# A change to a kernel

A Trainium2 kernel in Tile for eight cores. Each change is traced through the code before it is run; then its result is given, and at the end why.

## The inputs

From the reference program:

~~~python
kernel_name = 'mk_prb_d1_jaxref_r8_56cd9b'
~~~

The reference program's inputs, by name, type and shape, before any split over the cores:

~~~text
L0_attn_query: bfloat16 [16, 512, 128]
L0_attn_W_qkv: bfloat16 [384, 128]
L0_attn_b_qkv: bfloat16 [384]
L0_attn_W_out: bfloat16 [128, 128]
L0_attn_b_out: bfloat16 [128]
L0_attn_quantum_weights: bfloat16 [4, 8, 8]
L0_attn_photonic_phases: bfloat16 [16, 128]
L0_attn_entanglement_gates: bfloat16 [3, 8, 4]
L0_attn_superposition_logits: bfloat16 [4]
L0_ffn_Wg: bfloat16 [128, 8]
L0_ffn_W1: bfloat16 [8, 128, 512]
L0_ffn_b1: bfloat16 [8, 512]
L0_ffn_W2: bfloat16 [8, 512, 128]
L0_ffn_b2: bfloat16 [8, 128]
~~~

## The kernel

This version passes the check below.

~~~python
import math
import concourse.bass as bass
import concourse.tile as tile
from concourse import mybir
from concourse.libnrt import PhysicalAddress, get_dma_mask_from_physical, logical_to_physical_core_id
from concourse.masks import make_identity
F32 = mybir.dt.float32
BF16 = mybir.dt.bfloat16
U16 = mybir.dt.uint16
I32 = mybir.dt.int32
AF = mybir.ActivationFunctionType
OP = mybir.AluOpType
AX = mybir.AxisListType
PI = math.pi
def input_shard_spec():
    return {"L0_attn_query": (("core_a", "core_b", "hbm"), None, None)}
def kernel(tc: tile.TileContext, ins: dict, outs: list) -> None:
    nc = tc.nc
    v, s, g, t, sy = nc.vector, nc.scalar, nc.gpsimd, nc.tensor, nc.sync
    ins = {k: h[:] for k, h in ins.items()}
    x = ins["L0_attn_query"].flatten_outer_dims()
    out = outs[0][:].flatten_outer_dims()
    with (
        tc.tile_pool(name="con", bufs=1) as con,
        tc.tile_pool(name="wk", bufs=2) as wk,
        tc.tile_pool(name="hp", bufs=3, space=bass.MemoryType.PSUM) as hp,
        tc.tile_pool(name="fp", bufs=1, space=bass.MemoryType.PSUM) as fp,
        tc.tile_pool(name="ap", bufs=4, space=bass.MemoryType.PSUM) as ap,
    ):
        def C(shape, dt, name, tag=None):
            return con.tile(shape, dt, name=name, tag=tag or name)
        idf = C([128, 128], F32, "idf")
        make_identity(nc, idf[:])
        idb = C([128, 128], BF16, "idb")
        v.tensor_copy(idb[:], idf[:])
        xr = C([128, 8, 128], BF16, "xr")
        xv = x.rearrange("(r q) c -> r q c", q=8)
        for k in range(4):
            (sy if k % 2 == 0 else s).dma_start(out=xr[k * 32:k * 32 + 32], in_=xv[k * 32:k * 32 + 32])
        gt = C([128, 3, 8, 4], BF16, "gt")
        sy.dma_start(out=gt[:].rearrange("p a b c -> p (a b c)"),
                     in_=ins["L0_attn_entanglement_gates"].rearrange("a b c -> (a b c)").partition_broadcast(128))
        qwt = C([128, 4, 64], BF16, "qwt")
        sy.dma_start(out=qwt[:].rearrange("p a b -> p (a b)"),
                     in_=ins["L0_attn_quantum_weights"].rearrange("a b c -> (a b c)").partition_broadcast(128))
        ph = C([128, 1], BF16, "ph")
        pp = ins["L0_attn_photonic_phases"]
        sy.dma_start(out=ph[:], in_=bass.AP(pp.tensor, pp.offset, [[0, 8], [129, 16], [1, 1]]))
        wqkv = C([128, 3, 128], BF16, "wqkv")
        sy.dma_start(out=wqkv[:], in_=ins["L0_attn_W_qkv"].rearrange("(k p) c -> p k c", p=128))
        bq = C([1, 384], BF16, "bq")
        sy.dma_start(out=bq[:], in_=ins["L0_attn_b_qkv"].unsqueeze(0))
        wg16 = C([128, 8], BF16, "wg16")
        sy.dma_start(out=wg16[:], in_=ins["L0_ffn_Wg"])
        b1 = C([8, 512], BF16, "b1")
        sy.dma_start(out=b1[:], in_=ins["L0_ffn_b1"])
        b2 = C([9, 128], BF16, "b2")
        sy.dma_start(out=b2[0:8], in_=ins["L0_ffn_b2"])
        sy.dma_start(out=b2[8:9], in_=ins["L0_attn_b_out"].unsqueeze(0))
        sl = C([128, 4], BF16, "sl")
        sy.dma_start(out=sl[:], in_=ins["L0_attn_superposition_logits"].partition_broadcast(128))
        wout = C([128, 128], BF16, "wout")
        sy.dma_start(out=wout[:], in_=ins["L0_attn_W_out"])
        w1 = C([128, 8, 512], BF16, "w1")
        w1d = ins["L0_ffn_W1"].rearrange("e c h -> c e h")
        w2 = C([128, 8, 4, 128], BF16, "w2")
        w2d = ins["L0_ffn_W2"].rearrange("e (p b) c -> p e b c", b=4)
        for e in range(0, 8, 2):
            sy.dma_start(out=w1[:, e:e + 2, :], in_=w1d[:, e:e + 2, :])
            sy.dma_start(out=w2[:, e:e + 2], in_=w2d[:, e:e + 2])
        z0 = C([128, 1], F32, "z0")
        v.memset(z0[:], 0.0)
        z1 = C([128, 1], F32, "z1")
        s.activation(z1[:], z0[:], AF.Sqrt)
        eps = C([128, 1], F32, "eps")
        v.memset(eps[:], 1e-5)
        ones = C([128, 128], BF16, "ones")
        g.memset(ones[:], 1.0)
        mg = C([128, 4], F32, "mg")
        v.tensor_reduce(out=mg[:], in_=idf[:].rearrange("p (a g d) -> p g a d", a=2, g=4), axis=AX.XY, op=OP.add)
        mq = C([128, 8], F32, "mq")
        v.tensor_reduce(out=mq[:], in_=idf[:].rearrange("p (h q j) -> p q h j", h=2, q=8), axis=AX.XY, op=OP.add)
        md = C([128, 2], F32, "md")
        v.tensor_reduce(out=md[:], in_=idf[:].rearrange("p (a b d) -> p b a d", a=4, b=2), axis=AX.XY, op=OP.add)
        def rsqrt(dst, a, n, its=2):
            yy = wk.tile([128, n], F32, name="yy", tag="yy%d" % n, bufs=1)
            v.tensor_scalar(dst.bitcast(I32), a.bitcast(I32), 1, None, OP.logical_shift_right)
            v.tensor_scalar(dst.bitcast(I32), dst.bitcast(I32), -1.0, 1597463007.0, OP.mult, OP.add)
            for _ in range(its):
                v.tensor_tensor(yy[:], dst, dst, OP.mult)
                v.scalar_tensor_tensor(yy[:], yy[:], -0.5, a, OP.mult, OP.mult)
                v.scalar_tensor_tensor(dst, yy[:], 1.5, dst, OP.add, OP.mult)
        st = C([128, 8, 6], F32, "st")
        mv = C([128, 8, 2], F32, "mv")
        for b in range(8):
            v.bn_stats(st[:, b, :], xr[:, b, :])
        for b in range(8):
            v.bn_aggr(mv[:, b, :], st[:, b, :])
        rstd = C([128, 8], F32, "rstd")
        ve = C([128, 8], F32, "ve")
        s.activation(ve[:], mv[:, :, 1], AF.Sqrt, bias=eps[:])
        v.reciprocal(rstd[:], ve[:])
        nmr = C([128, 8], F32, "nmr")
        v.scalar_tensor_tensor(nmr[:], mv[:, :, 0], -1.0, rstd[:], OP.mult, OP.mult)
        xn = C([128, 8, 128], F32, "xn")
        for b in range(8):
            if b % 2 == 0:
                v.tensor_scalar(xn[:, b, :], xr[:, b, :], mv[:, b, 0:1], rstd[:, b:b + 1], OP.subtract, OP.mult)
            else:
                lni = s.activation(xn[:, b, :], xr[:, b, :], AF.Identity, bias=nmr[:, b:b + 1], scale=rstd[:, b:b + 1])
        wqkT = C([128, 256], BF16, "wqkT")
        wvT = C([128, 128], F32, "wvT")
        wps = ap.tile([128, 3, 128], BF16, name="wps", tag="a")
        for k in range(3):
            t.transpose(wps[:, k, :], wqkv[:, k, :], idb[:])
        s.copy(wqkT[:], wps[:, 0:2, :].rearrange("p a b -> p (a b)"))
        s.copy(wvT[:], wps[:, 2, :])
        wg = C([128, 8], F32, "wg")
        v.tensor_copy(wg[:], wg16[:])
        b1p = hp.tile([128, 42], BF16, name="b1p", tag="h")
        b1r = b1[:].rearrange("e (p b) -> e b p", b=4)
        for hb in range(4):
            t.transpose(b1p[:, hb * 8:hb * 8 + 8], b1r[:, hb, :], idb[0:8, 0:8])
        t.transpose(b1p[:, 32:41], b2[:], idb[0:9, 0:9])
        b1t = C([128, 41], F32, "b1t")
        v.tensor_copy(b1t[:], b1p[:, 0:41])
        b2t = C([128, 8], F32, "b2t")
        v.tensor_scalar(b2t[:], b1t[:, 32:40], b1t[:, 40:41], None, OP.add)
        xT32 = C([128, 1024], F32, "xT32")
        xT16 = C([128, 1024], BF16, "xT16")
        xg32 = xT32[:].rearrange("c (p g) -> c g p", g=8)
        xg16 = xT16[:].rearrange("c (p g) -> c g p", g=8)
        for hh in range(2):
            xp = ap.tile([128, 4, 128], F32, name="xp", tag="a")
            for b in range(4):
                t.transpose(xp[:, b, :], xn[:, hh * 4 + b, :], idf[:])
            xci = s.copy(xT16[:, hh * 512:hh * 512 + 512], xp[:].rearrange("p a b -> p (a b)"))
            v.tensor_copy(xT32[:, hh * 512:hh * 512 + 512], xp[:].rearrange("p a b -> p (a b)"))
        ang = C([128, 91], F32, "ang")
        phf = C([128, 1], F32, "phf")
        v.tensor_copy(phf[:], ph[:])
        hp2 = C([128, 3, 7], F32, "hp2")
        v.tensor_scalar_mul(hp2[:], gt[:, :, 0:7, 1], 0.5)
        ht2 = C([128, 3, 7], F32, "ht2")
        v.tensor_scalar_mul(ht2[:], gt[:, :, 0:7, 0], 0.5)
        dl = C([128, 2, 6], F32, "dl")
        v.tensor_tensor(dl[:], hp2[:, 0:2, 1:7], hp2[:, 1:3, 0:6], OP.subtract)
        for c in range(2):
            ph_c = -c * PI / 2
            v.tensor_scalar(ang[:, c * 7:c * 7 + 7], hp2[:, 0, :], -1.0, ph_c, OP.mult, OP.add)
            a7 = ang[:, 14:18].rearrange("p (k c) -> p k c", c=2)
            v.tensor_scalar(a7[:, :, c], hp2[:, 1:3, 6], -1.0, ph_c, OP.mult, OP.add)
            v.memset(ang[:, 18 + c:19 + c], ph_c)
            ad = ang[:, 20:44].rearrange("p (k c h) -> p k c h", k=2, c=2)
            v.tensor_scalar_add(ad[:, :, c, :], dl[:], ph_c)
            al = ang[:, 44:86].rearrange("p (c k i) -> p c k i", c=2, k=3)
            v.tensor_scalar_add(al[:, c], ht2[:], -(1 - 2 * c) * PI / 4)
        v.tensor_scalar(ang[:, 0:20], ang[:, 0:20], phf[:], None, OP.add)
        v.tensor_scalar_mul(ang[:, 86:87], phf[:], 2.0)
        v.tensor_scalar_add(ang[:, 87:91], qwt[:, :, 0], -PI / 2)
        rr = C([128, 91], F32, "rr")
        v.tensor_scalar_add(ang[:], ang[:], PI / 2)
        MG = 12582912.0
        v.tensor_scalar(rr[:], ang[:], 1.0 / (2 * PI), MG, OP.mult, OP.add)
        v.tensor_scalar_add(rr[:], rr[:], -MG)
        v.scalar_tensor_tensor(ang[:], rr[:], -2 * PI, ang[:], OP.mult, OP.add)
        PIF = 3.1415925
        v.tensor_scalar(ang[:], ang[:], PIF, -PIF, OP.min, OP.max)
        T = C([128, 91], F32, "T")
        with tc.issue_after(xci.ins):
            sin = s.activation(T[:], ang[:], AF.Sin)
        lam = C([128, 2, 3, 7], F32, "lam")
        v.tensor_scalar(lam[:].rearrange("p a b c -> p (a b c)"), T[:, 44:86], math.sqrt(2.0), -1.0, OP.mult, OP.add)
        le0 = C([128, 2, 7], F32, "le0")
        v.tensor_tensor(le0[:], lam[:, :, 0, :], T[:, 0:14].rearrange("p (c i) -> p c i", c=2), OP.mult)
        Td = T[:, 20:44].rearrange("p (k c h) -> p k c h", k=2, c=2)
        nsd = C([128, 2, 6], F32, "nsd")
        v.tensor_scalar_mul(nsd[:], Td[:, :, 1, :], -1.0)
        kap = C([128, 4], F32, "kap")
        v.tensor_tensor(kap[:], T[:, 87:91], T[:, 87:91], OP.mult)
        v.tensor_scalar(kap[:], kap[:], -0.0225, 0.0625, OP.mult, OP.add)
        lc = C([128, 4, 6], F32, "lc")
        for j, (c, co) in enumerate(((0, Td[:, 0, 0]), (1, Td[:, 0, 1]), (0, nsd[:, 0]), (1, Td[:, 0, 0]))):
            v.tensor_tensor(lc[:, j], co, lam[:, c, 1, 0:6], OP.mult)
        l7 = C([128, 2], F32, "l7")
        v.tensor_tensor(l7[:], lam[:, :, 1, 6], T[:, 14:16], OP.mult)
        dg = C([128, 46, 128], BF16, "dg", "qbd")
        def diag(h):
            cols = [Td[:, 0, 0, h:h + 1], Td[:, 0, 1, h:h + 1], nsd[:, 0, h:h + 1]] + [lc[:, j, h:h + 1] for j in range(4)]
            for j, col in enumerate(cols):
                g.tensor_scalar(dg[:, j * 6 + h, :], idb[:], col, 1.0, OP.mult, OP.mult)
        for h in range(5):
            diag(h)
        P2 = C([128, 2, 64], BF16, "P2")
        for c in range(2):
            v.tensor_tensor(P2[:, c], idb[:, 0:64], idb[:, 64:128], OP.add)
        cf = C([128, 27, 2], F32, "cf")
        v.tensor_copy(cf[:, 0:6, :].rearrange("p h c -> p c h"), Td[:, 1])
        v.tensor_copy(cf[:, 6:12, 0], nsd[:, 1])
        v.tensor_copy(cf[:, 6:12, 1], Td[:, 1, 0])
        v.tensor_copy(cf[:, 12:14, :], T[:, 16:20].rearrange("p (k c) -> p k c", c=2))
        for m in (0, 6):
            v.tensor_tensor(cf[:, 14 + m:20 + m, :].rearrange("p h c -> p c h"), cf[:, m:m + 6, :].rearrange("p h c -> p c h"),
                            lam[:, :, 2, 0:6], OP.mult)
        v.tensor_tensor(cf[:, 26, :], cf[:, 12, :], lam[:, :, 2, 6], OP.mult)
        rt = C([128, 27, 128], BF16, "rt", "D9")
        rt4 = rt[:].rearrange("p m (c x) -> p m c x", c=2)
        def regroup(eng, m0, m1):
            eng.tensor_tensor(rt4[:, m0:m1], P2[:].unsqueeze(1).to_broadcast([128, m1 - m0, 2, 64]),
                              cf[:, m0:m1, :].unsqueeze(3).to_broadcast([128, m1 - m0, 2, 64]), OP.mult)
        swp = C([128, 128], BF16, "swp")
        v.tensor_copy(swp[:, 0:64], idb[:, 64:128])
        v.tensor_scalar_mul(swp[:, 64:128], idb[:, 0:64], -1.0)
        qk16 = C([128, 16, 8, 16], BF16, "qk16", "Q4")
        sq = C([128, 8, 256], F32, "sq", "S16")
        ss = C([128, 8, 16], F32, "ss")
        nr = C([128, 8, 16], F32, "nr")
        pjs = []
        for pr in range(4):
            pj = ap.tile([128, 2, 256], F32, name="pj", tag="a")
            pjs.append(pj)
            t.matmul(pj[:], ones[0:1], bq[:, 0:256].unsqueeze(1).to_broadcast([1, 2, 256]), start=True, stop=False)
            for bb in range(2):
                ssm = t.matmul(pj[:, bb, :], xg16[:, pr * 2 + bb], wqkT[:], start=False, stop=(bb == 1))
            s.activation(sq[:, pr * 2:pr * 2 + 2, :], pj[:], AF.Square)
            ssr = v.tensor_reduce(out=ss[:, pr * 2:pr * 2 + 2, :],
                            in_=sq[:, pr * 2:pr * 2 + 2, :].rearrange("p b (h d) -> p b h d", d=16), axis=AX.X, op=OP.add)
        tmp = C([128, 8, 1024], BF16, "tmp")
        gate, last, pe_gate, gate_d, done = [sin], [sin], [ssm], [ssr], [None]
        units = [(0, 512, e) for e in range(8)] + [(512, 512, e) for e in range(7)]
        units += [(m0, 256, 7) for m0 in (512, 768)]
        def experts():
            def second(m0, w, e, hT):
                fo = fp.tile([128, 512], F32, name="fo", tag="f")
                for hb in range(4):
                    t.matmul(fo[:, 0:w], w2[:, e, hb, :], hT[:, hb, 0:w], start=(hb == 0), stop=(hb == 3))
                with tc.issue_after(gate_d[0].ins):
                    done[0] = v.scalar_tensor_tensor(tmp[:, e, m0:m0 + w], fo[:, 0:w], b2t[:, e:e + 1], cwB[:, e, m0:m0 + w], OP.add, OP.mult)
            prev = None
            for m0, w, e in units:
                w1r = w1[:, e, :].rearrange("c (p b) -> c b p", b=4)
                hT = wk.tile([128, 4, 512], BF16, name="hT", bufs=3)
                with tc.issue_after(gate[0].ins), tc.issue_after(pe_gate[0].ins):
                    for hb in range(4):
                        hps = hp.tile([128, 512], F32, name="hps", tag="h")
                        t.matmul(hps[:, 0:w], w1r[:, hb, :], xT16[:, m0:m0 + w], start=True, stop=True)
                        last[0] = s.activation(hT[:, hb, 0:w], hps[:, 0:w], AF.Gelu, bias=b1t[:, hb * 8 + e:hb * 8 + e + 1])
                yield
                if prev:
                    second(*prev)
                prev = (m0, w, e, hT)
                yield
            second(*prev)
        ffn = experts()
        def pump(n=1):
            for _ in range(int(2 * n)):
                next(ffn, None)
        pump()
        gps = fp.tile([128, 8, 8], F32, name="gps", tag="f")
        for q in range(8):
            t.matmul(gps[:, q, :], xT32[:, q * 128:q * 128 + 128], wg[:], start=True, stop=True)
        vn = C([128, 8, 128], F32, "vn")
        sqv = C([128, 8, 128], F32, "sqv")
        ssv = C([128, 8, 8], F32, "ssv")
        nrv = C([128, 8, 8], F32, "nrv")
        def project_v(hh):
            pv = hp.tile([128, 4, 128], F32, name="pv", tag="h")
            t.matmul(pv[:], ones[0:1], bq[:, 256:384].unsqueeze(1).to_broadcast([1, 4, 128]), start=True, stop=False)
            for b in range(4):
                t.matmul(pv[:, b, :], xg32[:, hh * 4 + b], wvT[:], start=False, stop=(b == 3))
            s.copy(vn[:, hh * 4:hh * 4 + 4, :], pv[:])
            s.activation(sqv[:, hh * 4:hh * 4 + 4, :], pv[:], AF.Square)
        project_v(0)
        ssf = ss[:].rearrange("p a b -> p (a b)")
        v.tensor_scalar_max(ssf, ssf, 1e-24)
        rsqrt(nr[:].rearrange("p a b -> p (a b)"), ssf, 128)
        for pr in range(4):
            qkm = v.tensor_tensor(qk16[:, :, pr * 2:pr * 2 + 2, :].rearrange("p h b d -> p b h d"),
                            pjs[pr][:].rearrange("p b (h d) -> p b h d", d=16),
                            nr[:, pr * 2:pr * 2 + 2, :].unsqueeze(3).to_broadcast([128, 2, 16, 16]), OP.mult)
        X = C([128, 8, 2, 128], BF16, "X", "xn")
        X2 = C([128, 7, 256], BF16, "X2")
        for hh in range(2):
            xp2 = ap.tile([128, 4, 2, 128], BF16, name="xp2", tag="a")
            for h4 in range(4):
                h = hh * 4 + h4
                for w in range(2):
                    xpi = t.transpose(xp2[:, h4, w, :], qk16[:, w * 8 + h].rearrange("p g d -> p (g d)"), idb[:])
            xi = v.tensor_copy(X[:, hh * 4:hh * 4 + 4], xp2[:])
            n = 4 - hh
            x2i = s.activation(X2[:, hh * 4:hh * 4 + n, :], xp2[:, 0:n].rearrange("p a b c -> p a (b c)"), AF.Square)
        gate[0], pe_gate[0] = x2i, xpi
        with tc.issue_after(xi.ins):
            gs = C([128, 8, 8], F32, "gs")
            v.tensor_copy(gs[:], gps[:])
            m1 = C([128, 8], F32, "m1")
            m2 = C([128, 8], F32, "m2")
            v.tensor_reduce(out=m1[:], in_=gs[:], axis=AX.X, op=OP.max)
            eq = C([128, 8, 8], F32, "eq")
            v.tensor_tensor(eq[:], gs[:], m1[:].unsqueeze(2).to_broadcast([128, 8, 8]), OP.is_equal)
            v.scalar_tensor_tensor(gs[:], eq[:], -1e30, gs[:], OP.mult, OP.add)
            v.tensor_reduce(out=m2[:], in_=gs[:], axis=AX.X, op=OP.max)
            eq2 = C([128, 8, 8], F32, "eq2")
            v.tensor_tensor(eq2[:], gs[:], m2[:].unsqueeze(2).to_broadcast([128, 8, 8]), OP.is_equal)
            v.tensor_tensor(m1[:], m1[:], m2[:], OP.subtract)
            s.activation(m1[:], m1[:], AF.Tanh, scale=0.5)
            v.tensor_scalar(m1[:], m1[:], 0.5, 0.5, OP.mult, OP.add)
            v.tensor_scalar(m2[:], m1[:], -1.0, 1.0, OP.mult, OP.add)
            cw = C([128, 8, 8], F32, "cw")
            cwq = cw[:].rearrange("p e q -> p q e")
            v.tensor_tensor(eq[:], eq[:], m1[:].unsqueeze(2).to_broadcast([128, 8, 8]), OP.mult)
            v.tensor_tensor(eq2[:], eq2[:], m2[:].unsqueeze(2).to_broadcast([128, 8, 8]), OP.mult)
            cwi = v.tensor_tensor(cwq, eq[:], eq2[:], OP.add)
            cwp = fp.tile([64, 128], F32, name="cwp", tag="f")
            t.transpose(cwp[:], cw[:].rearrange("p e q -> p (e q)"), idf[:])
            cwT = C([64, 128], BF16, "cwT")
            s.copy(cwT[:], cwp[:])
            cwd = tc.dram_tile([64, 128], BF16, name="cwd")
            sy.dma_start(out=cwd[:, :], in_=cwT[:])
            cwB = C([128, 8, 1024], BF16, "cwB", "S16")
            for e in range(0, 8, 2):
                sy.dma_start(out=cwB[:, e:e + 2].rearrange("p e m -> p (e m)"),
                             in_=cwd[e * 8:e * 8 + 16, :].rearrange("a b -> (a b)").partition_broadcast(128))
        with tc.issue_after(xpi.ins), tc.issue_after(x2i.ins):
            project_v(1)
        pump(2)
        Y3 = C([128, 3, 2, 8, 128], BF16, "Y3")
        Xf = X[:].rearrange("p h w q -> p h (w q)")
        groups = ((0, 4), (4, 7))
        def group_tiles(name, n):
            return [wk.tile([128, n, h1 - h0, 256], BF16, name="%s%d" % (name, gi), bufs=1) for gi, (h0, h1) in enumerate(groups)]
        F = group_tiles("F", 2)
        Y = wk.tile([128, 2, 7, 256], BF16, name="Y")
        for gi, (h0, h1) in enumerate(groups):
            for c in range(2):
                for i in range(h0, h1):
                    fi = (v, g)[c].tensor_scalar(F[gi][:, c, i - h0, :], X2[:, i, :], le0[:, c, i:i + 1],
                                            T[:, c * 7 + i:c * 7 + i + 1], OP.mult, OP.add)
            for c in range(2):
                y0i = v.tensor_tensor(Y[:, c, h0:h1], F[gi][:, c], Xf[:, h0 + 1:h1 + 1, :], OP.mult)
        with tc.issue_after(y0i.ins):
            for hh in range(2):
                v.tensor_reduce(out=ssv[:, hh * 4:hh * 4 + 4, :],
                                in_=sqv[:, hh * 4:hh * 4 + 4, :].rearrange("p b (h d) -> p b h d", d=16), axis=AX.X, op=OP.add)
            ssvf = ssv[:].rearrange("p a b -> p (a b)")
            v.tensor_scalar_max(ssvf, ssvf, 1e-24)
            rsqrt(nrv[:].rearrange("p a b -> p (a b)"), ssvf, 64)
        sg = C([128, 8, 16], F32, "sg")
        vs = C([128, 8, 8, 16], BF16, "vs")
        with tc.issue_after(fi.ins):
            diag(5)
            for c in range(2):
                g.tensor_scalar(dg[:, 42 + c, :], idb[:], T[:, 14 + c:15 + c], 1.0, OP.mult, OP.mult)
                g.tensor_scalar(dg[:, 44 + c, :], idb[:], l7[:, c:c + 1], 1.0, OP.mult, OP.mult)
            regroup(g, 0, 27)
        for k in range(2):
            S2 = group_tiles("S2", 2)
            F = group_tiles("F", 2)
            ct = group_tiles("ct", 1)
            for gi, h0, h1 in ((0, 0, 2), (0, 2, 4), (1, 4, 7)):
                o = gi * 4
                s.activation(S2[gi][:, :, h0 - o:h1 - o, :].rearrange("p c h n -> p c (h n)"),
                             Y[:, :, h0:h1, :].rearrange("p c h n -> p c (h n)"), AF.Square)
                cth = ct[gi][:, 0, h0 - o:h1 - o]
                v.tensor_tensor(cth, S2[gi][:, 0, h0 - o:h1 - o], S2[gi][:, 1, h0 - o:h1 - o], OP.add)
                n = min(h1, 6) - h0
                for c in range(2):
                    v.tensor_tensor(F[gi][:, c, h0 - o:h0 - o + n], cth[:, 0:n], Y[:, c, h0 + 1:h0 + n + 1, :], OP.mult)
                if h1 == 7:
                    v.tensor_tensor(F[gi][:, 0, 2, :], cth[:, 2], Xf[:, 7, :], OP.mult)
            if k == 1:
                for hh in range(2):
                    b4 = slice(hh * 4, hh * 4 + 4)
                    with tc.issue_after(fi.ins):
                        g.tensor_tensor(vn[:, b4].rearrange("p b (h d) -> p b h d", d=16),
                                        vn[:, b4].rearrange("p b (h d) -> p b h d", d=16),
                                        nrv[:, b4].unsqueeze(3).to_broadcast([128, 4, 8, 16]), OP.mult)
                    v.tensor_reduce(out=sg[:, b4], in_=vn[:, b4].rearrange("p b (h d) -> p b d h", d=16), axis=AX.X, op=OP.add)
                    v.tensor_scalar(sg[:, b4], sg[:, b4], 0.0, 2.0, OP.is_ge, OP.mult)
                    v.tensor_scalar_add(sg[:, b4], sg[:, b4], -1.0)
                    g.tensor_tensor(vs[:, :, b4].rearrange("p h g d -> p g h d"),
                                    vn[:, b4].rearrange("p g (h d) -> p g h d", d=16),
                                    sg[:, b4].unsqueeze(2).to_broadcast([128, 4, 8, 16]), OP.mult)
            Yn = wk.tile([128, 2, 7, 256], BF16, name="Y") if k == 0 else None
            pump()
            if k == 0:
                for h in range(7):
                    z = ap.tile([128, 2, 256], F32, name="z", tag="a")
                    for c in range(2):
                        if h == 6:
                            mm = [(42 + c, Xf[:, 7, :]), (44 + c, F[1][:, 0, 2, :])]
                        else:
                            Fh = F[h // 4][:, :, h % 4, :]
                            mm = [(c * 6 + h, Y[:, 0, h + 1, :]), ((12, 0)[c] + h, Y[:, 1, h + 1, :]),
                                  (18 + c * 6 + h, Fh[:, 0]), (30 + c * 6 + h, Fh[:, 1])]
                        for j, (m, rhs) in enumerate(mm):
                            t.matmul(z[:, c, :], dg[:, m, :], rhs, start=(j == 0), stop=(j == len(mm) - 1))
                    (v.tensor_copy, s.copy)[h % 2](Yn[:, :, h, :], z[:])
                qbd = C([128, 2, 4, 8, 128], BF16, "qbd")
            else:
                def transpose_v():
                    VL = C([128, 8, 2, 8, 8], BF16, "VL")
                    vp = ap.tile([128, 8, 128], BF16, name="vp", tag="a")
                    for h in range(8):
                        t.transpose(vp[:, h, :], vs[:, h].rearrange("p g d -> p (g d)"), idb[:])
                    vpr = vp[:].rearrange("p j (q x hf) -> p hf x q j", q=8, hf=2)
                    for hf in range(2):
                        s.copy(VL[:, :, hf], vpr[:, hf])
                    VT = C([128, 8, 128], BF16, "VT", "Q4")
                    vp2 = ap.tile([128, 8, 128], BF16, name="vp2", tag="a")
                    for k in range(8):
                        t.transpose(vp2[:, k, :], VL[:, k].rearrange("p a b c -> p (a b c)"), idb[:])
                    v.tensor_copy(VT[:], vp2[:])
                    Vb = C([128, 64, 8, 16], BF16, "Vb")
                    for q in range(8):
                        g.tensor_scalar(Vb[:, :, q, :], VT[:].rearrange("p a (b d) -> p (a b) d", d=16), mq[:, q:q + 1], 1.0,
                                        OP.mult, OP.mult)
                    return Vb
                for h0 in (0, 2, 4, 6):
                    gi, o = h0 // 4, h0 % 4
                    zs = [ap.tile([128, 2, 2, 128], F32, name="z", tag="a") for gh in range(2)]
                    for i in range(2):
                        h = h0 + i
                        if h == 7:
                            mm = [(13, Xf[:, 7, :])]
                        elif h == 6:
                            mm = [(12, Xf[:, 7, :]), (26, F[gi][:, 0, 2, :])]
                        else:
                            mm = [(c * 6 + h, Y[:, c, h + 1, :]) for c in range(2)]
                            mm += [(14 + c * 6 + h, F[gi][:, c, o + i, :]) for c in range(2)]
                        for j, (m, rhs) in enumerate(mm):
                            for gh in range(2):
                                lo = slice(gh * 64, gh * 64 + 64)
                                t.matmul(zs[gh][:, i].rearrange("p w q -> p (w q)"), rt[lo, m, :], rhs[lo],
                                         start=(j == 0), stop=(j == len(mm) - 1))
                    for gh in range(2):
                        (s.copy, v.tensor_copy)[gh](Y3[:, 0:2, gh, h0:h0 + 2, :].rearrange("p w h q -> p h w q"), zs[gh][:])
                    if h0 == 4:
                        Vb = transpose_v()
                    if o == 2:
                        hs = slice(h0 - 2, h0 + 2)
                        for gh in range(2):
                            kp = ap.tile([128, 512], F32, name="kp", tag="a")
                            t.matmul(kp[:], swp[:], Y3[:, 1, gh, hs, :], start=True, stop=True)
                            s.copy(Y3[:, 2, gh, hs, :], kp[:].rearrange("p (h q) -> p h q", h=4))
                        for g4 in (3, 0, 1, 2):
                            if g4 == 3 and h0 == 2:
                                g.tensor_scalar(qbd[:, :, g4, hs], Y3[:, 0, :, hs, :], mg[:, g4:g4 + 1], 1.0, OP.mult, OP.mult)
                            else:
                                v.tensor_scalar(qbd[:, :, g4, hs], Y3[:, 0, :, hs, :], mg[:, g4:g4 + 1], None, OP.mult)
            Y = Yn
            if k == 1:
                pump(2)
        wor = C([128, 8, 128], BF16, "wor")
        wor8 = C([128, 8, 8, 16], BF16, "wor8")
        v.tensor_copy(wor8[:], wout[:].rearrange("o (i d) -> o i d", d=16).unsqueeze(2).to_broadcast([128, 8, 8, 16]))
        for hh in range(2):
            wops = ap.tile([128, 4, 128], F32, name="wops", tag="a")
            for i4 in range(4):
                i = hh * 4 + i4
                t.matmul(wops[:, i4, :], wor8[:, i].rearrange("o q d -> o (q d)"), idb[:], start=True, stop=True)
            v.tensor_scalar(wor[:, hh * 4:hh * 4 + 4], wops[:], T[:, 86:87], None, OP.mult)
        slm = C([128, 1], F32, "slm")
        v.tensor_reduce(out=slm[:], in_=sl[:], axis=AX.X, op=OP.max)
        sup = C([128, 4], F32, "sup")
        v.tensor_scalar(sup[:], sl[:], slm[:], None, OP.subtract)
        e6 = C([128, 4], F32, "e6")
        sm = C([128, 1], F32, "sm")
        e12 = C([128, 1], F32, "e12")
        v.memset(e12[:], 1e-12)
        def shifted(sb):
            sqs = sqss[sb]
            A = wk.tile([128, 32, 8], F32, name="A", bufs=2)
            sqv = sqs[:].rearrange("p g a b c -> p (g a) b c")
            v.tensor_tensor(A[:], sqv[:, :, 0, :], sqv[:, :, 1, :], OP.add)
            mx = wk.tile([128, 32], F32, name="mx", bufs=2)
            v.tensor_reduce(out=mx[:], in_=A[:], axis=AX.X, op=OP.max)
            return A, v.tensor_tensor(A[:], A[:], mx[:].unsqueeze(2).to_broadcast([128, 32, 8]), OP.subtract)
        def expo(sb, A, after):
            E_ = wk.tile([128, 4, 32, 8], F32, name="E_", tag="Y")
            with tc.issue_after(after.ins):
                for c in range(4):
                    ei = s.activation(E_[:, c], A[:], AF.Exp, scale=kap[:, c:c + 1])
                if sb == 0:
                    with tc.issue_after(ei.ins):
                        ei = s.activation(sup[:], sup[:], AF.Exp)
            return E_, ei
        def normed(E_, after):
            Z = wk.tile([128, 128], F32, name="Z", bufs=2)
            Ev = E_[:].rearrange("p c n j -> p (c n) j")
            with tc.issue_after(after.ins):
                v.tensor_reduce(out=Z[:], in_=Ev, axis=AX.X, op=OP.add)
                v.reciprocal(Z[:], Z[:])
                n = v.tensor_tensor(Ev, Ev, Z[:].unsqueeze(2).to_broadcast([128, 128, 8]), OP.mult)
            return Ev, n
        def root(Ev, after):
            w16 = wk.tile([128, 4, 2, 128], BF16, name="w16", bufs=2)
            with tc.issue_after(after.ins):
                r = s.activation(w16[:].rearrange("p a b c -> p (a b c)"), Ev.rearrange("p a b -> p (a b)"), AF.Sqrt, bias=e12[:])
            w16s.append(w16)
            return r
        sqss, sqas, w16s = [], [], []
        for sb in range(2):
            sqs = C([128, 2, 16, 2, 8], F32, "sqs%d" % sb, ("X2", "sqv")[sb])
            sqss.append(sqs)
            sps = [ap.tile([128, 16, 16], F32, name="sp%d" % gh, tag="a") for gh in range(2)]
            for col in range(16):
                if col == 0:
                    pump()
                hf, q = col // 8, col % 8
                for gh in range(2):
                    for tt in range(4):
                        p = q * 16 + sb * 8 + tt * 2 + hf
                        sl_ = t.matmul(sps[gh][tt * 32:tt * 32 + 32, col, :], qbd[:, gh, :, :, p].rearrange("p a b -> p (a b)"),
                                       Y3[:, 1:3, gh, :, p], start=True, stop=True)
            for gh in range(2):
                sqa = s.activation(sqs[:, gh].rearrange("p a b c -> p (a b c)"), sps[gh][:].rearrange("p a b -> p (a b)"), AF.Square)
            sqas.append(sqa)
        A0, a0 = shifted(0)
        E0, ei = expo(0, A0, sqas[0])
        A1, a1 = shifted(1)
        E1, ei = expo(1, A1, ei)
        Ev0, n0 = normed(E0, a1)
        Ev1, n1 = normed(E1, n0)
        with tc.issue_after(n0.ins):
            v.tensor_reduce(out=sm[:], in_=sup[:], axis=AX.X, op=OP.add)
            v.reciprocal(sm[:], sm[:])
            v.tensor_scalar(sup[:], sup[:], sm[:], None, OP.mult)
            v.tensor_scalar_mul(e6[:], sup[:], 1e-6)
        r0 = root(Ev0, ei)
        gate[0] = root(Ev1, r0)
        wob = C([128, 8, 2, 128], BF16, "wob", "qbd")
        for q in range(2):
            g.tensor_scalar(wob[:, :, q, :], wor[:], md[:, q:q + 1], 1.0, OP.mult, OP.mult)
        acc = C([128, 2, 512], F32, "acc", "sqv")
        def presum(n, k):
            cols = slice(n * 512, n * 512 + 512)
            for e in range(1, k):
                g.tensor_tensor(acc[:, n] if e < k - 1 else tmp[:, 0, cols], acc[:, n] if e > 1 else tmp[:, 0, cols], tmp[:, e, cols], OP.add)
        presum(0, 8)
        am = C([128, 4, 2, 512], BF16, "am", "D9")
        Wbs = []
        def bounded(sb, part):
            Wi = Wbs[sb][:].rearrange("p c t f u -> p c (t f u)").bitcast(U16)
            amb = am[:, :, sb]
            ami = amb.bitcast(U16)
            if part == 0:
                v.tensor_scalar(ami, Wi, 0x7FFF, None, OP.bitwise_and)
                v.tensor_scalar(Wi, Wi, 0x8000, None, OP.bitwise_and)
                for c in range(4):
                    v.tensor_scalar(amb[:, c], amb[:, c], e6[:, c:c + 1], sup[:, c:c + 1], OP.max, OP.min)
            else:
                with tc.issue_after(done[0].ins):
                    v.tensor_tensor(ami, ami, Wi, OP.bitwise_or)
                    v.tensor_tensor(amb[:, 0:2], amb[:, 0:2], amb[:, 2:4], OP.add)
                    v.tensor_tensor(amb[:, 0], amb[:, 0], amb[:, 1], OP.add)
        for sb in range(2):
            pump()
            w16 = w16s[sb]
            wT = C([128, 4, 2, 128], BF16, "wT%d" % sb, ("xn", "vn")[sb])
            wp = ap.tile([128, 4, 2, 128], BF16, name="wp", tag="a")
            for c in range(4):
                for gh in range(2):
                    t.transpose(wp[:, c, gh, :], w16[:, c, gh, :], idb[:])
            for c in range(4):
                v.tensor_scalar(wT[:, c], wp[:, c], sup[:, c:c + 1], None, OP.mult)
            Wb = wk.tile([128, 4, 4, 2, 64], BF16, name="Wb", tag=("F0", "S20")[sb], bufs=1)
            for th in range(2):
                wvs = [ap.tile([128, 4, 2, 8, 8], F32, name="wv%d" % hf, tag="a") for hf in range(2)]
                for t2 in range(2):
                    for gg in range(8):
                        for hf in range(2):
                            lo = hf * 64
                            tt = th * 2 + t2
                            o = tt * 32 + (gg % 4) * 8
                            t.matmul(wvs[hf][:, :, t2, gg, :],
                                     Vb[lo:lo + 64, (sb * 4 + tt) * 8 + gg].rearrange("p a b -> p (a b)"),
                                     wT[lo:lo + 64, :, gg // 4, o:o + 8], start=True, stop=True)
                for hf in range(2):
                    (v.tensor_copy, s.copy)[sb](Wb[:, :, th * 2:th * 2 + 2, hf, :], wvs[hf][:].rearrange("p c t g i -> p c t (g i)"))
            Wbs.append(Wb)
            if sb == 0:
                bounded(0, 0)
                pump(0.5)
                bounded(0, 1)
        pump(0.5)
        bounded(1, 0)
        pump()
        bounded(1, 1)
        outr = out.rearrange("(k r q) c -> r k q c", k=8, q=8)
        yo = [C([128, w], BF16, "yo%d" % n) for n, w in enumerate((512, 256, 256))]
        ev = [C([128, 8, 512], BF16, "ev0", "Vb"), C([128, 8, 256], BF16, "ev1", "Y3"), wk.tile([128, 8, 256], BF16, name="ev2", tag="F0", bufs=1)]
        with tc.collective(replica_groups=[list(range(8))], shared_outs=[e_[:] for e_ in ev], sems=3) as cc:
            ms = am[:, 0].rearrange("p s (r i) -> p (s r) i", i=8)
            def begin(P):
                yp = ap.tile([128, 2, 128], F32, name="yp", tag="a")
                t.matmul(yp[:], idb[:], xr[:, P * 2:P * 2 + 2, :], start=True, stop=False)
                return yp
            def add(P, e, stop=False):
                for q2 in range(2):
                    m = (P * 2 + q2) * 128
                    t.matmul(yps[P][:, q2, :], tmp[:, e, m:m + 128], idb[:], start=False, stop=(stop and q2 == 1))
            def attend(Ps, stop=False):
                for i in range(8):
                    for P in Ps:
                        lo = slice(P * 32, P * 32 + 32)
                        t.matmul(yps[P][:], ms[lo, :, i], wob[lo, i], start=False, stop=(stop and i == 7))
            def send_ready(P):
                y = yo[max(P - 1, 0)]
                src = yps[P][:].rearrange("p q c -> p (q c)")
                if P < 2:
                    (v.tensor_copy, s.copy)[P](y[:, P * 256:P * 256 + 256], src)
                else:
                    v.tensor_copy(y[:, 0:128], src[:, 0:128])
                    s.copy(y[:, 128:256], src[:, 128:256])
            yps = [begin(P) for P in range(4)]
            add(0, 0)
            add(1, 0)
            pump()
            presum(1, 5)
            pump(0.5)
            attend((0, 1), True)
            pump(0.5)
            for P in range(2):
                send_ready(P)
            add(2, 0)
            add(3, 0)
            for e in (5, 6):
                pump()
                add(2, e)
                add(3, e)
            attend((2, 3))
            for _ in ffn:
                pass
            for P in (2, 3):
                add(P, 7, True)
                send_ready(P)
            for arm in tc.SwitchCoreId([mybir.EngineType.Pool, mybir.EngineType.SP]):
                rank = arm.logical % 8
                root = PhysicalAddress.from_phys(logical_to_physical_core_id(arm.logical - rank, arm.node_id_4) % 128,
                                                 node_id=arm.node_id_4)
                for n in range(3):
                    cc.remote_dma(ev[n][:, rank, :], yo[n][:], remote_sem=cc.sems[n], pid=root.pnc, routing_id=root.rid,
                                  dma_engine_mask=get_dma_mask_from_physical(arm.pa.phys, root.phys))
                if rank == 0:
                    for n in range(3):
                        peers = [PhysicalAddress.from_phys(logical_to_physical_core_id(arm.logical + r, arm.node_id_4) % 128,
                                                           node_id=arm.node_id_4) for r in range(8)]
                        inc = sum(get_dma_mask_from_physical(p.phys, root.phys).bit_count() for p in peers)
                        cc.wait_inc(cc.sems[n], inc, acquire=[ev[n][:]])
                        q0, q1 = ((0, 4), (4, 6), (6, 8))[n]
                        sy.dma_start(out=outr[:, :, q0:q1, :], in_=ev[n][:].rearrange("r k (q c) -> r k q c", c=128))
~~~

## The check

Each version is built for the chip and then run in the instruction-level simulator with its race detector on. The run must end, and the outputs must be finite and agree with the reference within bounds. A version can fail by a data race, a semaphore race, a deadlock, NaN or inf, wrong values, a read of memory that it has not written, or a refusal by the build. The simulator fills memory that was never written with NaN and refuses most reads of bytes that still belong to an earlier tile. Tile gives a tile its slot at its first write; tiles of one tag take their slots in the order in which the code first writes them, while other ready work may be reordered; a deadlock over slots is found when the kernel is built.

## Change 1, to the kernel above

~~~diff
--- before.py
+++ after.py
@@ -554,8 +554,8 @@
                     v.tensor_tensor(ami, ami, Wi, OP.bitwise_or)
                     v.tensor_tensor(amb[:, 0:2], amb[:, 0:2], amb[:, 2:4], OP.add)
                     v.tensor_tensor(amb[:, 0], amb[:, 0], amb[:, 1], OP.add)
-        for sb in range(2):
-            pump()
+        wTs, wTi = [], [None]
+        def weigh(sb):
             w16 = w16s[sb]
             wT = C([128, 4, 2, 128], BF16, "wT%d" % sb, ("xn", "vn")[sb])
             wp = ap.tile([128, 4, 2, 128], BF16, name="wp", tag="a")
@@ -563,26 +563,34 @@
                 for gh in range(2):
                     t.transpose(wp[:, c, gh, :], w16[:, c, gh, :], idb[:])
             for c in range(4):
-                v.tensor_scalar(wT[:, c], wp[:, c], sup[:, c:c + 1], None, OP.mult)
-            Wb = wk.tile([128, 4, 4, 2, 64], BF16, name="Wb", tag=("F0", "S20")[sb], bufs=1)
-            for th in range(2):
-                wvs = [ap.tile([128, 4, 2, 8, 8], F32, name="wv%d" % hf, tag="a") for hf in range(2)]
-                for t2 in range(2):
-                    for gg in range(8):
-                        for hf in range(2):
-                            lo = hf * 64
-                            tt = th * 2 + t2
-                            o = tt * 32 + (gg % 4) * 8
-                            t.matmul(wvs[hf][:, :, t2, gg, :],
-                                     Vb[lo:lo + 64, (sb * 4 + tt) * 8 + gg].rearrange("p a b -> p (a b)"),
-                                     wT[lo:lo + 64, :, gg // 4, o:o + 8], start=True, stop=True)
-                for hf in range(2):
-                    (v.tensor_copy, s.copy)[sb](Wb[:, :, th * 2:th * 2 + 2, hf, :], wvs[hf][:].rearrange("p c t g i -> p c t (g i)"))
-            Wbs.append(Wb)
-            if sb == 0:
-                bounded(0, 0)
-                pump(0.5)
-                bounded(0, 1)
+                wTi[0] = v.tensor_scalar(wT[:, c], wp[:, c], sup[:, c:c + 1], None, OP.mult)
+            wTs.append(wT)
+            Wbs.append(wk.tile([128, 4, 4, 2, 64], BF16, name="Wb", tag=("F0", "S20")[sb], bufs=1))
+        def average(sb, th):
+            wvs = [ap.tile([128, 4, 2, 8, 8], F32, name="wv%d" % hf, tag="a") for hf in range(2)]
+            for t2 in range(2):
+                for gg in range(8):
+                    for hf in range(2):
+                        lo = hf * 64
+                        tt = th * 2 + t2
+                        o = tt * 32 + (gg % 4) * 8
+                        t.matmul(wvs[hf][:, :, t2, gg, :],
+                                 Vb[lo:lo + 64, (sb * 4 + tt) * 8 + gg].rearrange("p a b -> p (a b)"),
+                                 wTs[sb][lo:lo + 64, :, gg // 4, o:o + 8], start=True, stop=True)
+            for hf in range(2):
+                (v.tensor_copy, s.copy)[sb](Wbs[sb][:, :, th * 2:th * 2 + 2, hf, :], wvs[hf][:].rearrange("p c t g i -> p c t (g i)"))
+        weigh(0)
+        average(0, 0)
+        weigh(1)
+        average(0, 1)
+        pump()
+        with tc.issue_after(wTi[0].ins):
+            bounded(0, 0)
+        average(1, 0)
+        pump(0.5)
+        average(1, 1)
+        pump(0.5)
+        bounded(0, 1)
         pump(0.5)
         bounded(1, 0)
         pump()
~~~

### Trace

1. The diff, in order.
 - The `for sb in range(2): pump()` header goes; `wTs`, `wTi` and `weigh(sb)` appear. `weigh` touches `wT0` (tag `xn`), `wT1` (tag `vn`) and one `wp` of PSUM tag `a`.
 - The scale loop now keeps its last instruction in `wTi[0]`; `Wb` is still allocated under tag `F0` or `S20`.
 - `average(sb, th)` holds the matmuls into two `wv` tiles of tag `a` and the copies to `Wbs[sb]`.
 - The new order is weigh 0, average (0,0), weigh 1, average (0,1), `pump()`, `bounded(0,0)` under `issue_after`, average (1,0), `pump(0.5)`, average (1,1), `pump(0.5)`, `bounded(0,1)`. The kept lines `pump(0.5)`, `bounded(1,0)`, `pump()` follow.

2. PSUM slots. Tag `a` has 4 slots. Can the new order block itself? The first writes run wp0, wv0 and wv1 of (0,0), wp1, then the pairs of (0,1), (1,0) and (1,1), then four `yp`. The pair of (0,1) needs two of the four tiles before it released. wp0 is freed by the four `v.tensor_scalar` of `weigh(0)`, and the (0,0) pair by its `v.tensor_copy` instructions. All of these are traced earlier and wait on nothing later. Each `wv` tile is 4·2·8·8·4 = 2048 bytes, one bank, as before. No cycle arises here.

3. Tags in SBUF. `wT1` under `vn` replaces `vn`, whose last readers are the `vs` multiplies and the `sg` reduction in k == 1, all traced before. `Wb` for sb = 1 takes `S20`. The last S20 tile is the k == 1 `S2`, read by the `ct` add. Its first write is now the copy of average (1,0), still after that. `wT0` under `xn` follows `X`, whose readers are the `rt` matmuls. `wTs[sb]` and `Wbs[sb]` are appended by `weigh(sb)` before any `average(sb, …)` indexes them. This place closes.

4. The new edge. `with tc.issue_after(wTi[0].ins): bounded(0, 0)` puts DVE work on `am` behind the last scale of `wT1`. Could that scale depend on `bounded(0,0)`? It needs wp1, which needs `w16s[1]` from `root(Ev1, r0)`, and `sup`. None of these reads `am` or `Wb`. `bounded(0,0)` itself reads all of `Wbs[0]`, whose th = 0 and th = 1 halves are both copied by the two `average(0, …)` calls traced earlier. The edge points backward and closes.

5. The operands inside `average` are the same slices: `Vb[lo:lo+64, …]` against `wTs[sb][lo:lo+64, …]`, both on the same 64 partitions, and the output is 128 partitions by 4·8 columns. The engines are DVE or ScalarE for the PSUM copies, which the Trainium skill's PSUM page permits. Legal.

6. The pumps remain. `pump(n)` calls `next(ffn, None)` `int(2 * n)` times. In `experts`, unit i does its first half on call 2i+1, and call 2i+2 runs `second` for unit i−1. So `second(unit i)`, which writes `tmp[:, e, m0:m0 + w]`, runs on call 2(i+1)+2 = 2i+4. Check: unit 0's `second` falls on call 4.

7. Calls up to the diff. `pump()` before `gps`: 2. `pump(2)` after `project_v(1)`: 6. k = 0 `pump()`: 8. k = 1 `pump()`: 10, then `pump(2)`: 14. Two `pump()` at col 0 of the score loops: 18. `presum(0, 8)` reads `tmp` of units 0 to 7, and unit 7's `second` is on call 18. The count agrees with the passing code with nothing to spare.

8. Calls through the region before the change: sb 0 `pump()` 20, `pump(0.5)` 21, sb 1 `pump()` 23, outer `pump(0.5)` 24, `pump()` after `bounded(1, 0)` 26, `pump()` before `presum(1, 5)` 28. After the change: `pump()` 20, `pump(0.5)` 21, `pump(0.5)` 22, kept `pump(0.5)` 23, kept `pump()` 25, `pump()` before `presum(1, 5)` 27. The rewrite drops exactly one call.

9. Does anything depend on call 28? `presum(1, 5)` runs `for e in range(1, 5)` over `cols` 512 to 1023. Trips: e = 1 adds `tmp[:, 0, 512:1024]` and `tmp[:, 1, 512:1024]` into `acc[:, 1]`; e = 2 and e = 3 add onto it; e = 4 adds `tmp[:, 4, cols]` and stores to `tmp[:, 0, cols]`. The writer for e = 4 is unit 8+4 = 12, `(512, 512, 4)`, whose `second` falls on call 2·12+4 = 28. Only 27 calls have been made, and call 27 is unit 13's first half. Units 8 to 11 had theirs on calls 20, 22, 24 and 26, so only e = 4 is missing.

10. Could Tile order the late write before this read? It tracks dependencies from the traced sequence. At the `presum` add no write to `tmp[:, 4, 512:1024]` has been traced, so no wait on one exists. The later `second(unit 12)` becomes a write after a read and is held behind it. `tmp` has its own tag in `con` with one buffer, so nothing else writes those bytes under that name. The GpSimd add therefore reads bytes that were never written, on every schedule.

11. The lag continues. In `for e in (5, 6)`, the pumps reach 29 and 31, while units 13 and 14 run `second` on calls 30 and 32. So `add(2, 5)`, `add(3, 5)`, `add(2, 6)` and `add(3, 6)` also take `tmp` columns not yet written as stationary operands. For e = 7, `for _ in ffn` drains the generator first, so those columns are present.

12. `bounded(0, 1)` uses `issue_after(done[0].ins)`. `done[0]` is the last traced `second`, on call 22, unit 9. It depends on `fo` and `cwB`, not on `am`, so no cycle follows.

13. Weighing. Slots, tags, operands and the new edge hold. The fault is the lost half pump: the e = 4 add of `presum(1, 5)` reads `tmp[:, 4, 512:1024]` before any write of it, with four matmul groups failing the same way later. The fill of unwritten memory is NaN, so NaN would spread from it, but the cause and the first event is the read itself. It is certain, independent of timing. The forecast is a read of never-written memory, with NaN as the alternative naming.

Verdict before the run: it reads memory that it has not written, or goes out of bounds (chance of passing: 3 in 100).

### Result

The version read memory that it had not written, or went out of bounds.

~~~text
concourse.bass_interp.WorkerFailure: Worker process crashed during simulation: 1 (exit code 1), 2 (exit code 1), 3 (exit code 1), 4 (exit code 1), 5 (exit code 1), 6 (exit code 1), 7 (exit code 1), 8 (exit code 1)
Worker 1 raised RuntimeError: Attempt to read data for sbuf tensor tmp_360 (id: 63) accessed memory that's uninitialized
(The other workers' errors are in this exception's `raised`, and on stderr.)
~~~

## Trying a fix

Steps 8 to 10 found it: `tmp_360` in worker 1's message is `tmp`, and call 27 of `ffn` precedes the e = 4 read in `presum(1, 5)`, which needs call 28. One half pump must return; placed before `bounded(0, 1)`, it restores the passing count from there onward.

~~~diff
--- before.py
+++ after.py
@@ -590,5 +590,5 @@
         pump(0.5)
         average(1, 1)
-        pump(0.5)
+        pump()
         bounded(0, 1)
         pump(0.5)
~~~

The calls now stand at 20, 21, 23, 24, 26 and 28 before `presum(1, 5)`, so unit 12's `second` is traced before its read. The two half pumps that follow reach 30, and the e = 5 and e = 6 pumps reach 32 and 34, which covers units 13 and 14. `done[0]` at `bounded(0, 1)` stays unit 9's, so that edge is unchanged. The remaining risk is an ordering fault of the new interleaving that the read hid; the recounted tags show none. Chance of passing: 91 in 100.

The patched version passed the check.

The run confirms that the read of unwritten `tmp` is gone and that no ordering fault showed behind it; the patched version was not run on a chip. The patch cures the fault by tracing the write before its reader. All of the new order of `weigh` and `average` stays. Adding the half pump directly before `presum(1, 5)` would restore the same total.

## Why change 1 failed

The rule comes from the code: `tmp[:, 4, 512:1024]` is written only when `second` runs for unit 12, and each `next(ffn, None)` passes one of the two yields of a unit. Outside a loop, and without a manual dependency, Tile makes a read wait only for a write traced before it. What protected the e = 4 read was the full `pump()` that each pass of the old `for sb in range(2)` loop began with. Together with the other pumps they brought the write in on the last call before `presum(1, 5)`, with none to spare.

By the code a chip would be harmed too (not run): leftover SBUF bytes would enter `tmp[:, 0, cols]` and then `yps[2]` and `yps[3]`, and expert 4's share of those columns would be lost.

The trace in hindsight. Steps 8 and 9 decided it, and the recount agrees with them. Step 11 is false: "the pumps reach 29 and 31". Two `pump(0.5)` lines after `presum(1, 5)` make calls 28 and 29 in the failing version, so the loop's pumps reach 31 and 33. Unit 13 has its `second` on call 30 and unit 14 on call 32, so `add` for e = 5 and 6 reads written columns. Step 13's "four matmul groups failing the same way later" falls with it; neither the failing nor the patched version has that second fault. Step 6's rule misses the last unit, 16, whose `second` follows the loop on call 35. Step 3 leaves out the DVE multiplies and `dg` matmuls that also read `X`, all traced earlier. Neither slip changes the verdict. The result settles that unwritten `tmp` bytes are refused at the read rather than carried on as NaN.

To carry over. When a change rearranges code that steps a generator, total the steps before and after at each consumer of what the generator writes, counting half steps and every call up to that consumer.
